# A change to a kernel

A Trainium2 kernel in Tile for eight cores. Each change is traced through the code before it is run; then its result is given, and at the end why.

## The inputs

From the reference program:

~~~python
kernel_name = 'mk_seq_postln_d1_jaxref_r8_3d908b'
~~~

The reference program's inputs, by name, type and shape, before any split over the cores:

~~~text
L0_attn_x: bfloat16 [4, 1024, 128]
L0_attn_ln_w: bfloat16 [128]
L0_attn_ln_b: bfloat16 [128]
L0_attn_W_in: bfloat16 [128, 512]
L0_attn_conv_w: bfloat16 [256, 1, 4]
L0_attn_conv_b: bfloat16 [256]
L0_attn_W_xproj: bfloat16 [256, 136]
L0_attn_W_dt: bfloat16 [8, 256]
L0_attn_b_dt: bfloat16 [256]
L0_attn_A_log: bfloat16 [256, 64]
L0_attn_D: bfloat16 [256]
L0_attn_W_out: bfloat16 [256, 128]
L0_ffn_router_w: bfloat16 [4, 128, 4]
L0_ffn_router_b: bfloat16 [4, 4]
L0_ffn_ln_g: bfloat16 [4, 4, 128]
L0_ffn_ln_b: bfloat16 [4, 4, 128]
L0_ffn_w1: bfloat16 [4, 4, 128, 512]
L0_ffn_b1: bfloat16 [4, 4, 512]
L0_ffn_w2: bfloat16 [4, 4, 512, 128]
L0_ffn_b2: bfloat16 [4, 4, 128]
~~~

## The kernel

This version passes the check below.

~~~python
from contextlib import ExitStack
import concourse.bass as bass
import concourse.tile as tile
from concourse import mybir
from concourse.replica_groups import get_cc_xor_peer_info
DT = mybir.dt
F32, BF = DT.float32, DT.bfloat16
ALU = mybir.AluOpType
AF = mybir.ActivationFunctionType
AX = mybir.AxisListType
PSUM = bass.MemoryType.PSUM
T = 1024
NW = 34
TP = 1056
EPS = 1e-5
P8 = ("core_a", "core_b")
L0 = "L0_attn_"
LF = "L0_ffn_"
def input_shard_spec():
    return {
        L0 + "x": (P8, None, None),
        L0 + "W_dt": (None, "hbm"),
        L0 + "b_dt": ("hbm",),
        L0 + "A_log": ("hbm", None),
        L0 + "D": ("hbm",),
        L0 + "W_out": ("hbm", None),
    }
def _bc(ap, dim, n):
    a = [list(d) for d in ap.ap]
    a.insert(dim, [0, n])
    return bass.AP(ap.tensor, ap.offset, a)
def _ap(ap, dims):
    return bass.AP(ap.tensor, ap.offset, [list(ap.ap[0])] + [list(d) for d in dims])
def kernel(tc, ins, outs):
    nc = tc.nc
    out = outs[0]
    i = {k[len(L0):] if k.startswith(L0) else k[len(LF):]: v for k, v in ins.items() if k.startswith(L0)}
    f = {k[len(LF):]: v for k, v in ins.items() if k.startswith(LF)}
    V, S, G, PE, SY = nc.vector, nc.scalar, nc.gpsimd, nc.tensor, nc.sync
    with ExitStack() as es:
        cst = es.enter_context(tc.tile_pool(name="cst", bufs=1))
        big = es.enter_context(tc.tile_pool(name="big", bufs=1))
        wk = es.enter_context(tc.tile_pool(name="wk", bufs=2))
        pid = nc.partition_id()
        h = pid % 2
        man = ExitStack()
        man.enter_context(tc.manual_schedule(engines={mybir.EngineType.PE, mybir.EngineType.Activation,
                                                      mybir.EngineType.DVE, mybir.EngineType.Pool}))
        x_sb = big.tile([128, 8, 128], BF, name="x_sb")
        xv = i["x"][0].rearrange("(t p) m -> p t m", p=128)
        wxi = big.tile([128, 2, 128], BF, name="wxi")
        wz = big.tile([128, 128], BF, name="wz")
        cw = big.tile([128, 2, 512], BF, name="cw")
        wx = big.tile([128, 2, 136], BF, name="wx")
        wdt = cst.tile([8, 128], BF, name="wdt")
        pp = cst.tile([128, 6], BF, name="pp")
        wout = big.tile([128, 128], BF, name="wout")
        alog = big.tile([128, 64], BF, name="alog")
        Win = i["W_in"]
        cwf = i["conv_w"].rearrange("d o k -> o (d k)")
        def col(eng, k, src):
            eng.dma_start(out=pp[:, k : k + 1], in_=src.rearrange("(d o) -> d o", o=1))
        offs = [h * 128, (1 - h) * 128]
        NL = "natural_log_exp_and_others"
        S.preload_act_table_set(NL)
        SY.dma_start(out=x_sb[:, 0:2], in_=xv[:, 0:2])
        SY.dma_start(out=cw[:, 0, :], in_=cwf[:, bass.ds(offs[0] * 4, 512)].broadcast_to([128, 512]))
        SY.dma_start(out=wxi[:, 0, :], in_=Win[:, bass.ds(offs[0], 128)])
        col(S, 0, i["ln_w"])
        col(S, 1, i["ln_b"])
        SY.dma_start(out=cw[:, 1, :], in_=cwf[:, bass.ds(offs[1] * 4, 512)].broadcast_to([128, 512]))
        SY.dma_start(out=wxi[:, 1, :], in_=Win[:, bass.ds(offs[1], 128)])
        col(SY, 4, i["conv_b"][bass.ds(offs[0], 128)])
        SY.dma_start(out=alog[:], in_=i["A_log"][:, :])
        col(SY, 5, i["conv_b"][bass.ds(offs[1], 128)])
        SY.dma_start(out=wx[:, 0, :], in_=i["W_xproj"][bass.ds(offs[0], 128), :])
        SY.dma_start(out=wx[:, 1, :], in_=i["W_xproj"][bass.ds(offs[1], 128), :])
        SY.dma_start(out=wdt[:], in_=i["W_dt"][:, :])
        col(SY, 2, i["b_dt"])
        SY.dma_start(out=x_sb[:, 2:8], in_=xv[:, 2:8])
        SY.dma_start(out=wz[:], in_=Win[:, bass.ds(h * 128 + 256, 128)])
        col(SY, 3, i["D"])
        SY.dma_start(out=wout[:], in_=i["W_out"][:, :])
        ones = cst.tile([128, 128], BF, name="ones")
        V.memset(ones[:], 1.0)
        ident = cst.tile([128, 128], BF, name="ident")
        G.affine_select(out=ident[:], in_=ones[:], pattern=[[-1, 128]], base=0, channel_multiplier=1,
                        compare_op=ALU.is_equal, fill=0.0)
        ec = cst.tile([128, 6], F32, name="ec")
        V.memset(ec[:], -0.5)
        epst = cst.tile([128, 1], F32, name="epst")
        V.memset(epst[:], EPS)
        u = big.tile([128, 2, TP], BF, name="u")
        sz = big.tile([128, T], BF, name="sz")
        dl = big.tile([128, TP], BF, name="dl")
        dtu = big.tile([128, TP], BF, name="dtu")
        Cb = big.tile([128, TP, 2], BF, name="Cb")
        yg1 = big.tile([128, TP], BF, name="yg1")
        xnT = big.tile([128, 3 + T], BF, name="xnT")
        V.memset(xnT[:, 0:3], 0.0)
        V.memset(u[:, :, T:], 0.0)
        V.memset(dl[:, T:], 0.0)
        V.memset(dtu[:, T:], 0.0)
        mj = cst.tile([128, 8], F32, name="mj")
        V.reduce_sum(mj[:], ident[:].rearrange("p (g a) -> p a g", a=8), axis=AX.X)
        mg = cst.tile([128, 8], F32, name="mg")
        V.reduce_sum(mg[:], ident[:].rearrange("p (d g a) -> p g d a", d=2, g=8), axis=AX.XY)
        mdh = cst.tile([128, 2], F32, name="mdh")
        V.reduce_sum(mdh[:], ident[:].rearrange("p (d a) -> p d a", d=2), axis=AX.X)
        i64 = cst.tile([128, 64], F32, name="i64")
        V.reduce_sum(i64[:], ident[:].rearrange("p (d r) -> p r d", d=2), axis=AX.X)
        ei = cst.tile([128, 64], F32, name="ei")
        V.memset(ei[:, 32:33], 0.0)
        V.tensor_copy(ei[:, 0:32], i64[:, 0:32])
        V.tensor_copy(ei[:, 33:64], i64[:, 32:63])
        mwq = cst.tile([128, 4], F32, name="mwq")
        V.reduce_sum(mwq[:], ei[:].rearrange("p (w t) -> p w t", t=16), axis=AX.X)
        mtf = cst.tile([128, 16], F32, name="mtf")
        V.reduce_sum(mtf[:], ei[:].rearrange("p (w t) -> p t w", t=16), axis=AX.X)
        mt = cst.tile([128, 16], BF, name="mt")
        V.tensor_copy(mt[:], mtf[:])
        ms1 = cst.tile([128, 1], F32, name="ms1")
        V.tensor_scalar(ms1[:], i64[:, 0:1], -1.0, 1.0, op0=ALU.mult, op1=ALU.add)
        mB0 = cst.tile([128, 4, 2], BF, name="mB0")
        mB1 = cst.tile([128, 4, 2], BF, name="mB1")
        xo = big.tile([128, 4, 128], BF, name="xo")
        snd = big.tile([128, 4, 128], BF, name="snd")
        rcv = big.tile([128, 4, 128], BF, name="rcv")
        res = big.tile([128, 4, 128], BF, name="res")
        every = big.tile([128, 8, 4, 128], BF, name="every")
        dA = [big.tile([128, 2, 64, 32], F32, name=f"dA{k}") for k in range(2)]
        for k in range(2):
            G.memset(dA[k][:, :, :, 0:1], 0.0)
        G.memset(every[:], 0.0)
        ps = es.enter_context(tc.tile_pool(name="ps", bufs=1, space=PSUM))
        st = big.tile([128, 8, 6], F32, name="st")
        mv = big.tile([128, 8, 2], F32, name="mv")
        rstd = big.tile([128, 8], F32, name="rstd")
        def ln_stats(t0, t1):
            for t in range(t0, t1):
                V.bn_stats(st[:, t, :], x_sb[:, t, :])
            for t in range(t0, t1):
                V.bn_aggr(mv[:, t, :], st[:, t, :])
        def ln_hat(t0, t1, E):
            xh = big.tile([128, t1 - t0, 128], BF, name=f"xh{t0}")
            for t in range(t0, t1):
                E.tensor_scalar(xh[:, t - t0, :], x_sb[:, t, :], mv[:, t, 0:1], rstd[:, t : t + 1], op0=ALU.subtract, op1=ALU.mult)
            return xh
        def ln_turn(t0, t1, xh, tag, act):
            pt = ps.tile([128, 128 * (t1 - t0)], BF, name="pt", tag=tag)
            for t in range(t1 - t0):
                PE.transpose(pt[:, t * 128 : t * 128 + 128], xh[:, t, :], ident[:])
            dst = xnT[:, 3 + t0 * 128 : 3 + t1 * 128]
            if act:
                S.activation(dst, pt[:], AF.Identity, bias=ppf[:, 1:2], scale=ppf[:, 0:1])
            else:
                V.tensor_scalar(dst, pt[:], ppf[:, 0:1], ppf[:, 1:2], op0=ALU.mult, op1=ALU.add)
        wck = big.tile([128, 2, 4, 128], BF, name="wck")
        def fold(eng, q):
            eng.tensor_tensor(wck[:, q], _bc(wxi[:, q, :], 1, 4), cw[:, q, :].rearrange("p (d k) -> p k d", k=4), ALU.mult)
        def conv(cs, q, tag):
            n = cs.stop - cs.start
            pc = ps.tile([128, n], F32, name="pc", tag=tag, bufs=2 if tag == "d" else 1)
            for k in range(4):
                PE.matmul(pc[:], wck[:, q, k, :], xnT[:, cs.start + k : cs.stop + k], start=k == 0, stop=k == 3)
            return S.activation(u[:, q, cs], pc[:], AF.Silu, bias=ppf[:, 4 + q : 5 + q])
        def gatez(cs, tag):
            pz = ps.tile([128, cs.stop - cs.start], F32, name="pz", tag=tag, bufs=2 if tag == "d" else 1)
            PE.matmul(pz[:], wz[:], xnT[:, 3 + cs.start : 3 + cs.stop], start=True, stop=True)
            S.activation(sz[:, cs], pz[:], AF.Silu)
        drs = {}
        def delta_low(cs, E):
            n = cs.stop - cs.start
            pr = ps.tile([8, n], F32, name="pr", tag="m")
            for q in range(2):
                PE.matmul(pr[:], wx[:, q, 0:8], u[:, q, cs], start=q == 0, stop=q == 1)
            dr = wk.tile([8, n], BF, name=f"dr{cs.start}", bufs=1)
            (V.tensor_copy if E is V else S.copy)(dr[:], pr[:])
            drs[cs.start] = dr
        def delta_soft(cs, E, tag):
            n = cs.stop - cs.start
            pd = ps.tile([128, n], F32, name="pd", tag=tag)
            PE.matmul(pd[:], wdt[:], drs[cs.start][:], start=True, stop=True)
            xx = wk.tile([128, n], F32, name="xx")
            ab = wk.tile([128, n], F32, name="ab")
            S.activation(ab[:], pd[:], AF.Abs, bias=ppf[:, 2:3])
            if E is not V:
                S.activation(xx[:], pd[:], AF.Relu, bias=ppf[:, 2:3])
            S.activation(ab[:], ab[:], AF.Exp, scale=-1.0)
            S.activation(ab[:], ab[:], AF.Ln, bias=1.0)
            if E is V:
                V.tensor_scalar(xx[:], pd[:], ppf[:, 2:3], 0.0, op0=ALU.add, op1=ALU.max)
            E.tensor_tensor(dl[:, cs], xx[:], ab[:], ALU.add)
            E.tensor_tensor(dtu[:, cs], dl[:, cs], u[:, 0, cs], ALU.mult)
        def cproj(cs, tag):
            pC = ps.tile([128, cs.stop - cs.start], F32, name="pC", tag=tag)
            for q in range(2):
                PE.matmul(pC[:], wcx[:, q, :], u[:, q, cs], start=q == 0, stop=q == 1)
            for d in range(2):
                S.copy(Cb[d * 64 : d * 64 + 64, cs, d], pC[d * 64 : d * 64 + 64, :])
        c0 = slice(0, 256)
        ln_stats(0, 2)
        S.activation(rstd[:, 0:2], mv[:, 0:2, 1], AF.Ln, bias=epst[:, 0:1])
        S.activation(rstd[:, 0:2], rstd[:, 0:2], AF.Exp, scale=-0.5)
        nA = big.tile([128, 64], F32, name="nA")
        S.activation(nA[:], alog[:], AF.Exp)
        S.preload_act_table(AF.Silu)
        fold(V, 0)
        ppf = cst.tile([128, 6], F32, name="ppf")
        V.tensor_copy(ppf[:, 0:2], pp[:, 0:2])
        xh0 = ln_hat(0, 2, V)
        ln_turn(0, 2, xh0, "u0", False)
        fold(V, 1)
        V.tensor_copy(ppf[:, 4:6], pp[:, 4:6])
        Aw = big.tile([128, 8, 128], BF, name="Aw")
        Ad = big.tile([128, 2, 64], BF, name="Ad")
        for d in range(2):
            G.tensor_scalar(Ad[:, d, :], nA[:], mdh[:, d : d + 1], -1.0, op0=ALU.mult, op1=ALU.mult)
        for g in range(8):
            G.tensor_scalar(Aw[:, g, :], Ad[:].rearrange("p d n -> p (d n)"), mg[:, g : g + 1], None, op0=ALU.mult)
        conv(c0, 0, "d")
        first_silu = conv(c0, 1, "d")
        S.preload_act_table_set(NL)
        mjb = cst.tile([128, 8, 62], BF, name="mjb")
        V.tensor_copy(mjb[:], _bc(mj[:], 2, 62))
        V.tensor_tensor(mB0[:], _bc(mwq[:], 2, 2), _bc(mdh[:], 1, 4), ALU.mult)
        V.tensor_copy(ppf[:, 2:3], pp[:, 2:3])
        V.tensor_scalar(mB1[:], mB0[:], ms1[:], None, op0=ALU.mult)
        delta_low(c0, V)
        ln_stats(2, 8)
        G.tensor_scalar(rstd[:, 2:8], mv[:, 2:8, 1], EPS, None, op0=ALU.add)
        G.tensor_tensor(rstd[:, 2:8], rstd[:, 2:8], ec[:], ALU.pow)
        delta_soft(c0, V, "u0")
        xh1 = ln_hat(2, 8, G)
        wcx = big.tile([128, 2, 128], BF, name="wcx")
        for q in range(2):
            G.tensor_copy(wcx[:, q].rearrange("p (d n) -> p d n", d=2), _bc(wx[:, q, 72:136], 1, 2))
        Dd = cst.tile([128, 2, 2, 64], BF, name="Dd")
        w1p = big.tile([128, 16, 512], BF, name="w1p")
        w2 = big.tile([128, 16, 4, 128], BF, name="w2")
        lgr = big.tile([32, 128], BF, name="lgr")
        b1r = big.tile([128, 512], BF, name="b1r")
        b2r = big.tile([128, 512], BF, name="b2r")
        rw = big.tile([128, 4, 4], BF, name="rw")
        rwf = big.tile([128, 4, 4], F32, name="rwf")
        rb = big.tile([1, 16], BF, name="rb")
        rbf = big.tile([1, 16], F32, name="rbf")
        onef = big.tile([1, 128], F32, name="onef")
        G.memset(onef[:], 1.0)
        lgf = big.tile([128, 2, 16], F32, name="lgf")
        tri = big.tile([128, 4, 4], F32, name="tri")
        identf = cst.tile([128, 128], F32, name="identf")
        id2 = cst.tile([128, 128], BF, name="id2")
        def bd_rows(cp):
            t0 = 62 * cp
            pb = ps.tile([128, 128], F32, name="pb", tag="m", bufs=1)
            for d in range(2):
                for q in range(2):
                    PE.matmul(pb[d * 64 : d * 64 + 64, 0:64], u[:, q, t0 : t0 + 64], wx[:, q, 8:72], start=q == 0, stop=q == 1)
            for d in range(2):
                PE.matmul(pb[d * 64 : d * 64 + 64, 64:128], dtu[:, t0 : t0 + 64], ident[:, d * 64 : d * 64 + 64], start=True, stop=True)
            bd = wk.tile([128, 128], BF, name="bd")
            S.copy(bd[:], pb[:])
            return bd
        def spread_delta(cp, E):
            t0 = 62 * cp
            dB = wk.tile([128, 8, 62], BF, name="dB")
            E.tensor_tensor(dB[:], _bc(dl[:, t0 + 1 : t0 + 63], 1, 8), mjb[:], ALU.mult)
            return dB
        def spread_bd(cp, bd, E1, E2):
            lB = wk.tile([128, 4, 2, 64], BF, name="lB", bufs=3)
            mB = mB0 if cp == 0 else mB1
            E1.tensor_tensor(lB[:].rearrange("p a b n -> p (a b) n"), _bc(bd[:, 0:64], 1, 8),
                             _bc(mB[:].rearrange("p a b -> p (a b)"), 2, 64), ALU.mult)
            rD = wk.tile([128, 64, 16], BF, name="rD", bufs=3)
            for a, b in ((0, 32), (32, 64)) if E2 is V else ((0, 64),):
                E2.tensor_tensor(rD[:, a:b], _bc(bd[:, 64 + a : 64 + b], 2, 16), _bc(mt[:], 1, b - a), ALU.mult)
            return lB, rD
        def decay(cp, g, dB):
            pa = ps.tile([128, 8, 64], F32, name="pa", tag="d", bufs=2)
            PE.matmul(pa[:, :, 0:62], Aw[:, g, :], dB[:], start=True, stop=True)
            return S.activation(dA[cp % 2][:, :, g * 8 : g * 8 + 8, 1:32].rearrange("p w j s -> p j w s"),
                         pa[:, :, 0:62].rearrange("p j (w s) -> p j w s", w=2), AF.Exp)
        NC = 17
        dBs, LR = {}, {}
        dBs[0] = spread_delta(0, V)
        bd0 = bd_rows(0)
        LR[0] = spread_bd(0, bd0, V, V)
        dBs[1] = spread_delta(1, V)
        for g in range(4):
            decay(0, g, dBs[0])
        bd1 = bd_rows(1)
        LR[1] = spread_bd(1, bd1, G, G)
        G.memset(rcv[:], 0.0)
        G.memset(Cb[0:64, :, 1:2], 0.0)
        G.memset(Cb[64:128, :, 0:1], 0.0)
        G.tensor_copy(ppf[:, 3:4], pp[:, 3:4])
        for d in range(2):
            for w in range(2):
                G.tensor_scalar(Dd[:, d, w, :], i64[:], ppf[:, 3:4], mdh[:, d : d + 1], op0=ALU.mult, op1=ALU.mult)
        late = []
        late.append(SY.dma_start(out=xo[:], in_=i["x"][0].rearrange("(t r p) m -> p t r m", p=128, r=2)[:, :, bass.ds(h, 1), :].rearrange("p t r m -> p t (r m)")))
        G.memset(b1r[:], 0.0)
        G.memset(b2r[:], 0.0)
        late.append(SY.dma_start(out=lgr[0:16], in_=f["ln_g"].rearrange("l e h -> (l e) h")))
        late.append(SY.dma_start(out=lgr[16:32], in_=f["ln_b"].rearrange("l e h -> (l e) h")))
        late.append(SY.dma_start(out=b1r[0:16], in_=f["b1"].rearrange("l e f -> (l e) f")))
        late.append(SY.dma_start(out=b2r[0:4], in_=f["b2"].rearrange("l e h -> l (e h)")))
        late.append(SY.dma_start(out=rw[:], in_=f["router_w"].rearrange("l h e -> h l e")))
        late.append(SY.dma_start(out=rb[:], in_=f["router_b"].rearrange("(o l) e -> o (l e)", o=1)))
        w1t = []
        for le in range(16):
            t = wk.tile([128, 512], BF, name="w1t", bufs=4)
            late.append(SY.dma_start(out=t[:], in_=f["w1"][le // 4, le % 4]))
            w1t.append(t)
            late.append(SY.dma_start(out=w2[:, le], in_=f["w2"][le // 4, le % 4].rearrange("(c f) h -> f c h", c=4)))
        for dm in late:
            tc.add_manual_dep(dm.ins, first_silu.ins.name, mybir.DependencyInfo(mybir.DependencyClass.Sync, mybir.DependencyReason.DATA), reason="late load")
        coll = es.enter_context(tc.collective(replica_groups=[list(range(8))], shared_outs=[rcv[:], every[:]], sems=8))
        def moe_consts():
            G.tensor_scalar(b1r[:], b1r[:], 1.0 / 128, None, op0=ALU.mult)
            G.tensor_copy(rwf[:], rw[:])
            G.tensor_copy(identf[:], ident[:])
            G.tensor_scalar(id2[:], ident[:], 2.0, None, op0=ALU.mult)
            G.memset(tri[:], 0.0)
            for e in range(1, 4):
                G.memset(tri[:, e, 0:e], 1e-30)
            G.tensor_copy(rbf[:], rb[:])
            pg = ps.tile([128, 32], BF, name="pg", tag="m")
            PE.transpose(pg[:], lgr[:], ident[0:32, 0:32])
            S.copy(lgf[:].rearrange("p a b -> p (a b)"), pg[:])
            G.tensor_tensor(lgf[:, 1], lgf[:, 1], lgf[:, 0], ALU.subtract)
            G.tensor_scalar(lgf[:, 1], lgf[:, 1], 1.0 / 128, None, op0=ALU.mult)
        lws = {}
        def moe_lw(le):
            lw = wk.tile([128, 128], BF, name="lw")
            G.tensor_scalar(lw[:], ident[:], lgf[:, 0, le : le + 1], lgf[:, 1, le : le + 1], op0=ALU.mult, op1=ALU.add)
            lws[le] = lw
        def moe_prep(le):
            pw = ps.tile([128, 512], F32, name="pw", tag="m")
            PE.matmul(pw[:], lws[le][:], w1t[le][:], start=True, stop=False)
            PE.matmul(pw[:], _ap(ident[:, le : le + 1], [(0, 128)]), b1r[:], start=False, stop=True)
            S.copy(w1p[:, le], pw[:])
        own = big.tile([128, 4, 128], F32, name="own")
        ygs = {}
        def gate(t, E):
            cs = slice(t * 256, t * 256 + 256)
            yg = wk.tile([128, 2, 128], BF, name="yg")
            E.tensor_tensor(yg[:].rearrange("p r m -> p (r m)"), yg1[:, cs], sz[:, cs], ALU.mult)
            ygs[t] = yg
        def send(t, E=None):
            yg = ygs[t]
            pq = ps.tile([128, 2, 128], F32, name="pq", tag="m")
            PE.matmul(pq[:, 0, :], yg[:, bass.ds(1 - h, 1), :].rearrange("p r m -> p (r m)"), wout[:], start=True, stop=True)
            PE.matmul(pq[:, 1, :], yg[:, bass.ds(h, 1), :].rearrange("p r m -> p (r m)"), wout[:], start=True, stop=False)
            PE.matmul(pq[:, 1, :], id2[:], xo[:, t, :], start=False, stop=True)
            cp = V.tensor_copy if E is V else S.copy
            cp(snd[:, t, :], pq[:, 0, :])
            cp(own[:, t, :], pq[:, 1, :])
            for arm in tc.SwitchCoreId([mybir.EngineType.Pool]):
                peer = get_cc_xor_peer_info(arm.logical, 1, node_id_4=arm.node_id_4)
                coll.remote_dma(rcv[:, t, :], snd[:, t, :], remote_sem=coll.sems[t], pid=peer.peer_pid,
                                routing_id=peer.peer_routing_id, dma_engine_mask=peer.peer_dma_mask)
                coll.wait_inc(coll.sems[t], bin(peer.peer_dma_mask).count("1"), acquire=[rcv[:, t, :]])
        x1 = big.tile([128, 4, 128], F32, name="x1")
        s6 = big.tile([128, 4, 6], F32, name="s6")
        m2 = big.tile([128, 4, 2], F32, name="m2")
        ra = big.tile([128, 4, 128], F32, name="ra")
        def norm1(t, E):
            E.tensor_tensor(ra[:, t, :], own[:, t, :], rcv[:, t, :], ALU.add)
        def norm2(t):
            V.bn_stats(s6[:, t, :], ra[:, t, :])
            V.bn_aggr(m2[:, t, :], s6[:, t, :])
        units = [(cp, w, jh) for cp in range(NC) for w in range(2 if cp < NC - 1 else 1) for jh in range(2)]
        hts, pus = {}, {}
        def drive(k):
            cp, w, jh = units[k]
            lB, rD = LR[cp]
            first = cp == 0 and w == 0
            pu = ps.tile([128, 32, 32], F32, name="pu", tag=f"u{jh}", bufs=1)
            for b in range(2):
                j0 = jh * 32 + b * 16
                for q in range(2):
                    PE.matmul(pu[:, b * 16 : b * 16 + 16, q * 16 : q * 16 + 16],
                              lB[:, w * 2 + q].rearrange("p d n -> p (d n)"), rD[:, j0 : j0 + 16, :],
                              start=q == 0, stop=q == 1 and first)
            if not first:
                for b in range(2):
                    j0 = jh * 32 + b * 16
                    src = hts[cp][:, 0, j0 : j0 + 16, 31] if w else hts[cp - 1][:, 1, j0 : j0 + 16, 31]
                    PE.matmul(pu[:, b * 16 : b * 16 + 16, 0], ident[:], src, start=False, stop=True)
            pus[k] = pu
        def scan(k):
            cp, w, jh = units[k]
            V.tensor_tensor_scan(hts[cp][:, w, jh * 32 : jh * 32 + 32, :].rearrange("p j s -> p (j s)"),
                                 dA[cp % 2][:, w, jh * 32 : jh * 32 + 32, :].rearrange("p j s -> p (j s)"),
                                 pus[k][:].rearrange("p j s -> p (j s)"), 0.0, ALU.mult, ALU.add)
        ENDS = (3, 4, 8, 12, 15, 16)
        pys = {"p": None, "p0": 0}
        def contract(cp, s0, s1, jh=None):
            nw = 2 if cp < NC - 1 else 1
            t0 = 62 * cp
            ht = hts[cp]
            if pys["p"] is None:
                pys["p"] = ps.tile([128, 4, 32, 2, 2], F32, name="py", tag="y", bufs=1)
                pys["p0"] = cp
                npair = min(e for e in ENDS if e >= cp) - cp + 1
                for w in range(nw):
                    for d in range(2):
                        PE.matmul(pys["p"][0 : 64 * nw, 0:npair, :, w, d], Dd[:, d, 0:nw, :].rearrange("p w j -> p (w j)"),
                                  _ap(u[:, 0, 62 * cp + 31 * w :], [(62, npair), (1, 32)]), start=w == 0 and d == 0, stop=False)
            py = pys["p"]
            j0, j1 = (0, 64 * nw) if jh is None else (jh * 32, jh * 32 + 32)
            for s in range(s0, s1):
                PE.matmul(py[j0:j1, cp - pys["p0"], s, 0:nw], _ap(ht[:, 0, j0, s:], [(32, j1 - j0)]),
                          _ap(Cb[:, t0 + s :, :], [(62, nw), (1, 2)]), start=False, stop=s == 31 and cp in ENDS)
        def evict(cp):
            nw = 2 if cp < NC - 1 else 1
            py, p0 = pys["p"], pys["p0"]
            npair = cp - p0 + 1
            tb = 62 * p0
            for w in range(nw):
                for d in range(2):
                    S.copy(_ap(yg1[d * 64 : d * 64 + 64, tb + 31 * w :], [(62, npair), (1, 32)]),
                           py[w * 64 : w * 64 + 64, 0:npair, :, w, d])
            pys["p"] = None
        c1, c2 = slice(256, 512), slice(512, 1024)
        def rest(step):
            if step == 0:
                ln_turn(2, 8, xh1, "y", True)
            elif step == 1:
                cproj(c0, "m")
                S.preload_act_table(AF.Silu)
            elif step == 2:
                for q in range(2):
                    conv(c1, q, "d")
            elif step == 3:
                for q in range(2):
                    conv(c2, q, "d")
            elif step == 5:
                delta_low(c1, G)
            elif step == 6:
                delta_soft(c1, G, "m")
            elif step == 10:
                cproj(c1, "m")
            elif step == 12:
                delta_low(c2, G)
            elif step == 14:
                delta_soft(c2, G, "m")
            elif step == 16:
                cproj(c2, "m")
        ms = es.enter_context(tc.tile_pool(name="ms", bufs=2))
        o = out.rearrange("b (t r p) m -> p t r b m", r=2, p=128)
        xs = [x1[:, t, :] for t in range(4)]
        st8, xT8, hh8, cm8 = {}, {}, {}, {}
        def rsqrt(m):
            r = ms.tile([128, 1], F32, name="r", bufs=8)
            G.tensor_scalar(r[:], m[:, 1:2], EPS, None, op0=ALU.add)
            G.tensor_tensor(r[:], r[:], ec[:, 0:1], ALU.pow)
            return r
        def stats(src):
            sb = ms.tile([128, 6], F32, name="sb", bufs=8)
            m = ms.tile([128, 2], F32, name="mm", bufs=8)
            V.bn_stats(sb[:], src)
            V.bn_aggr(m[:], sb[:])
            return m, rsqrt(m)
        def norm(dst, src, mr, E):
            E.tensor_scalar(dst, src, mr[0][:, 0:1], mr[1][:], op0=ALU.subtract, op1=ALU.mult)
        def norm3(t, E, n):
            m = m2[:, t, :]
            r = rsqrt(m)
            k = ms.tile([128, 1], F32, name="rk1", bufs=4)
            G.tensor_tensor(k[:], r[:], r[:], ALU.mult)
            G.tensor_tensor(k[:], k[:], m[:, 1:2], ALU.mult)
            G.tensor_scalar(k[:], k[:], EPS, None, op0=ALU.add)
            G.tensor_tensor(k[:], k[:], ec[:, 0:1], ALU.pow)
            G.tensor_tensor(k[:], k[:], r[:], ALU.mult)
            E.tensor_scalar(x1[:, t, :], ra[:, t, :], m[:, 0:1], r[:], op0=ALU.subtract, op1=ALU.mult)
            xh = ms.tile([128, 128], BF, name="xhm", bufs=4)
            E.tensor_scalar(xh[:], ra[:, t, :], m[:, 0:1], k[:], op0=ALU.subtract, op1=ALU.mult)
            hh8[n] = xh
            xin[n] = x1[:, t, :]
        TI = [0, 0, 0, 1, 0, 1, 1, 2, 1, 3, 2, 3, 2, 3, 2, 3]
        LI = [TI[:n].count(TI[n]) for n in range(16)]
        xin = {}
        def fA(n):
            xin[n] = xs[TI[n]]
            st8[n] = stats(xin[n])
        def fP(n, E=None):
            pf = ps.tile([128, 128], F32, name="pf", tag="m")
            PE.transpose(pf[:], xin[n], identf[:])
            xf = ms.tile([128, 128], F32, name="xf", bufs=3)
            (V.tensor_copy if E is V else S.copy)(xf[:], pf[:])
            cm8[n] = xf
        def fN(n, E=None):
            xh = ms.tile([128, 128], BF, name="xhm", bufs=4)
            norm(xh[:], xin[n], st8[n], E or V)
            hh8[n] = xh
        def fT(n, tag="y"):
            pt = ps.tile([128, 128], BF, name="ptm", tag=tag)
            PE.transpose(pt[:], hh8[n][:], ident[:])
            xT8[n] = pt
        def fX(n, act=False):
            xT = ms.tile([128, 128], BF, name="xT", bufs=3)
            if act:
                S.activation(xT[:], xT8[n][:], AF.Identity, bias=1.0)
            else:
                V.tensor_scalar(xT[:], xT8[n][:], 1.0, None, op0=ALU.add)
            xT8[n] = xT
        def fL(n):
            l = LI[n]
            pl = ps.tile([128, 4], F32, name="pl", tag="m")
            PE.matmul(pl[:], cm8[n][:], rwf[:, l, :], start=True, stop=False)
            PE.matmul(pl[:], onef[:], rbf[:, l * 4 : l * 4 + 4], start=False, stop=True)
            cm8[n] = pl
        def r_lo(n, E):
            lo = ms.tile([128, 4], F32, name="lo", bufs=4)
            if E is V:
                V.tensor_scalar(lo[:], cm8[n][:], 0.5, None, op0=ALU.mult)
            else:
                S.activation(lo[:], cm8[n][:], AF.Copy, scale=0.5)
            cm8[n] = {"lo": lo, "gt": ms.tile([128, 4, 4], F32, name="gt", bufs=3), "rk": ms.tile([128, 4], F32, name="rk", bufs=4),
                      "se": ms.tile([128, 4], F32, name="se", bufs=4), "mi": ms.tile([128, 4], F32, name="mi", bufs=4),
                      "th": ms.tile([128, 4], F32, name="th", bufs=4), "md": ms.tile([128, 1], F32, name="md", bufs=4)}
        def r_sub(n):
            c = cm8[n]
            V.tensor_tensor(c["gt"][:], _bc(c["lo"][:], 2, 4), _bc(c["lo"][:], 1, 4), ALU.subtract)
        def r_lt(n):
            c = cm8[n]
            V.tensor_tensor(c["gt"][:], c["gt"][:], tri[:], ALU.is_lt)
        def r_red(n):
            V.reduce_sum(cm8[n]["rk"][:], cm8[n]["gt"][:], axis=AX.X)
        def r_mid(n):
            c = cm8[n]
            V.scalar_tensor_tensor(c["mi"][:], c["rk"][:], 2.0, c["lo"][:], op0=ALU.is_lt, op1=ALU.mult, accum_out=c["md"][:])
        def r_sel(n):
            V.tensor_scalar(cm8[n]["se"][:], cm8[n]["rk"][:], 2.0, -0.5, op0=ALU.is_lt, op1=ALU.mult)
        def fR(n):
            c = cm8[n]
            lo, gt, rk, se, mi = (c[q] for q in ("lo", "gt", "rk", "se", "mi"))
            G.tensor_tensor(gt[:], _bc(lo[:], 2, 4), _bc(lo[:], 1, 4), ALU.subtract)
            G.tensor_tensor(gt[:], gt[:], tri[:], ALU.subtract)
            G.tensor_scalar(gt[:], gt[:], 0.0, None, op0=ALU.is_lt)
            G.tensor_tensor(gt[:, :, 0:2], gt[:, :, 0:2], gt[:, :, 2:4], ALU.add)
            G.tensor_tensor(rk[:], gt[:, :, 0], gt[:, :, 1], ALU.add)
            G.tensor_scalar(se[:], rk[:], 2.0, None, op0=ALU.is_lt)
            G.tensor_tensor(mi[:], se[:], lo[:], ALU.mult)
            G.tensor_tensor(mi[:, 0:2], mi[:, 0:2], mi[:, 2:4], ALU.add)
            G.tensor_tensor(c["md"][:], mi[:, 0:1], mi[:, 1:2], ALU.add)
            G.tensor_scalar(se[:], se[:], -0.5, None, op0=ALU.mult)
        def fH(n):
            c = cm8[n]
            S.activation(c["th"][:], c["lo"][:], AF.Tanh, bias=c["md"][:], scale=-2.0)
        def fC(n, onpool=False):
            c = cm8[n]
            cm = ms.tile([128, 4], F32, name="cm", bufs=4)
            if onpool:
                G.tensor_scalar(c["th"][:], c["th"][:], 1.0, None, op0=ALU.subtract)
                G.tensor_tensor(cm[:], c["th"][:], c["se"][:], ALU.mult)
            else:
                V.scalar_tensor_tensor(cm[:], c["th"][:], 1.0, c["se"][:], op0=ALU.subtract, op1=ALU.mult)
            cm8[n] = cm
        def up(n, part, early=False):
            l = LI[n]
            if part == 0:
                hh8[n] = ms.tile([128, 16, 128], BF, name="hh", bufs=3)
            c = 4 if early else 8
            for a in range(part * 8, part * 8 + 8, c):
                ph = ps.tile([128, c, 128], F32, name="ph", tag="d" if early else f"u{part}", bufs=2 if early else 1)
                for b in range(c):
                    fc = a + b
                    PE.matmul(ph[:, b, :], w1p[:, l * 4 + fc // 4, (fc % 4) * 128 : (fc % 4) * 128 + 128], xT8[n][:], start=True, stop=True)
                S.activation(hh8[n][:, a : a + c, :], ph[:], AF.Gelu)
        py8 = {}
        def down(n, half):
            l, hh = LI[n], hh8[n]
            py2 = ps.tile([128, 2, 128], F32, name="py2", tag="d", bufs=2)
            PE.matmul(py2[:].rearrange("p e m -> p (e m)"), _ap(ident[:, l : l + 1], [(0, 128)]), b2r[:, half * 256 : half * 256 + 256], start=True, stop=False)
            for b in range(2):
                e = half * 2 + b
                for c in range(4):
                    PE.matmul(py2[:, b, :], hh[:, e * 4 + c, :], w2[:, l * 4 + e, c, :], start=False, stop=b == 1 and c == 3)
            py8[n, half] = py2
        def comb(n, half):
            cm, x, py2 = cm8[n], xin[n], py8.pop((n, half))
            if half == 0:
                xn = ms.tile([128, 128], F32, name="xn", bufs=8)
                xs[TI[n]] = xn[:]
            xn = xs[TI[n]]
            for b in range(2):
                e = half * 2 + b
                V.scalar_tensor_tensor(xn, py2[:, b, :], cm[:, e : e + 1], x if e == 0 else xn, op0=ALU.mult, op1=ALU.add)
        yvs = {}
        def down_scan(n):
            cm = cm8[n]
            yv = ms.tile([128, 4, 128], BF, name="yv")
            for half in range(2):
                down(n, half)
                py2 = py8.pop((n, half))
                for b in range(2):
                    e = half * 2 + b
                    S.activation(yv[:, e, :], py2[:, b, :], AF.Identity, scale=cm[:, e : e + 1])
            yvs[n] = yv
        def sum_scan(n):
            yv = yvs[n]
            pv = ps.tile([128, 128], F32, name="pv", tag="m")
            for e in range(4):
                PE.matmul(pv[:], ident[:], yv[:, e, :], start=e == 0, stop=e == 3)
            xn = ms.tile([128, 128], F32, name="xn", bufs=8)
            S.copy(xn[:], pv[:])
            G.tensor_tensor(xn[:], xn[:], xin[n], ALU.add)
            xs[TI[n]] = xn[:]
        fins = {}
        def final_add(t, E):
            fin = ms.tile([128, 128], F32, name="fin", bufs=4)
            E.tensor_tensor(fin[:], xs[t], x1[:, t, :], ALU.add)
            fins[t] = fin
        def final_stats(t):
            fins[t] = (fins[t], stats(fins[t][:]))
        def final_send(t, E):
            fin, mr = fins[t]
            norm(res[:, t, :], fin[:], mr, E)
            for arm in tc.SwitchCoreId([mybir.EngineType.Pool]):
                rank = arm.logical % 8
                if rank:
                    peer = get_cc_xor_peer_info(arm.logical, rank, node_id_4=arm.node_id_4)
                    coll.remote_dma(every[:, rank, t, :], res[:, t, :], remote_sem=coll.sems[4 + t], pid=peer.peer_pid,
                                    routing_id=peer.peer_routing_id, dma_engine_mask=peer.peer_dma_mask)
                else:
                    inc = sum(bin(get_cc_xor_peer_info(arm.logical ^ k, k, node_id_4=arm.node_id_4).peer_dma_mask).count("1") for k in range(1, 8))
                    coll.wait_inc(coll.sems[4 + t], inc, acquire=[every[:, :, t, :]])
            SY.dma_start(out=o[:, t, 0, 0, :], in_=res[:, t, :])
            ev = every[:].rearrange("p (b r) t m -> p b r t m", r=2)
            SY.dma_start(out=o[:, t, 1, :, :], in_=ev[:, :, 1, t, :])
            SY.dma_start(out=o[:, t, 0, 1:, :], in_=ev[:, 1:, 0, t, :])
        tail = {}
        def at(k, fn):
            tail.setdefault(k, []).append(fn)
        first = {}
        def pre(k, fn):
            first.setdefault(k, []).append(fn)
        def scan_item(n, k0, b):
            if LI[n]:
                at(k0, lambda: fA(n))
                at(k0 + 1, lambda: fN(n, G))
                (pre if b else at)(k0 + 1 + b, lambda: fP(n))
                at(k0 + 2 + b, lambda: (fT(n, "m"), fX(n, True)))
            else:
                pre(k0 + 2 + b, lambda: fP(n))
                at(k0 + 2 + b, lambda: (fT(n, "m"), fX(n, True)))
            pre(k0 + 3 + b, lambda: (fL(n), r_lo(n, S)))
            at(k0 + 3 + b, lambda: fR(n))
            at(k0 + 5 + b, lambda: fC(n, True))
            at(k0 + 6 + b, lambda: down_scan(n))
            at(k0 + 7 + b, lambda: sum_scan(n))
        GELU = {34: [0], 42: [1], 50: [2], 51: [3], 58: [4], 59: [5]}
        for n, (k0, b) in enumerate(((30, 0), (38, 0), (46, 0), (46, 1), (54, 0), (54, 1))):
            scan_item(n, k0, b)
        at(62, lambda: final_add(0, G))
        at(63, lambda: final_stats(0))
        at(64, lambda: final_send(0, G))
        at(62, lambda: S.preload_act_table(AF.Gelu))
        at(62, lambda: fA(6))
        at(63, lambda: (fN(6, G), fP(6)))
        pre(64, lambda: fP(7))
        at(64, lambda: (fT(6, "m"), fX(6, True)))
        pre(65, lambda: (fL(6), r_lo(6, S), fT(7, "m"), fX(7, True)))
        at(65, lambda: (fR(6), fL(7), r_lo(7, S), fR(7)))
        hts[0] = wk.tile([128, 2, 64, 32], BF, name="ht", bufs=3)
        drive(0)
        for g in range(4, 8):
            decay(0, g, dBs[0])
        todo = {}
        preps = 0
        for k, (cp, w, jh) in enumerate(units):
            slot = k % 4
            if slot == 0 and cp + 1 < NC:
                hts[cp + 1] = wk.tile([128, 2, 64, 32], BF, name="ht", bufs=3)
            if k + 1 < len(units):
                drive(k + 1)
            scan(k)
            for fn in first.get(k, []):
                fn()
            gel = GELU.get(k, [])
            if cp == 0:
                if slot < 2:
                    for g in range(slot * 4, slot * 4 + 4):
                        decay(1, g, dBs[1])
                if slot == 1:
                    bd = bd_rows(2)
                    dBs[2] = spread_delta(2, G)
                    LR[2] = spread_bd(2, bd, G, G)
            else:
                if k == 4:
                    gatez(slice(0, 512), "d")
                    gatez(slice(512, 1024), "d")
                    S.preload_act_table_set(NL)
                for n in gel:
                    up(n, 0, True)
                if cp + 1 < NC:
                    busy = k - slot + 2 in GELU or cp + 1 == NC - 1
                    for g in ((slot * 4, slot * 4 + 1, slot * 4 + 2, slot * 4 + 3) if slot < 2 else ()) if busy else (slot * 2, slot * 2 + 1):
                        last_exp = decay(cp + 1, g, dBs[cp + 1])
                if cp < NC - 1:
                    contract(cp - 1, slot * 8, slot * 8 + 8)
                elif slot == 0:
                    contract(cp - 1, 0, 32)
                    evict(cp - 1)
                else:
                    contract(cp, 0, 32, 0)
                if slot == 1 and cp + 2 < NC:
                    bd = bd_rows(cp + 2)
                    dBs[cp + 2] = spread_delta(cp + 2, G)
                    LR[cp + 2] = spread_bd(cp + 2, bd, G, G)
                if slot == 0 and cp == 3:
                    moe_consts()
                    moe_lw(0)
                elif 4 <= cp and preps < 16:
                    moe_prep(preps)
                    preps += 1
                    if preps < 16:
                        moe_lw(preps)
                for n in gel:
                    up(n, 1, True)
                    if n < 6:
                        fH(n)
                        if k + 1 not in GELU:
                            S.preload_act_table_set(NL)
                if k + 1 in GELU and not gel:
                    S.preload_act_table(AF.Gelu)
            rest(k)
            for fn in todo.pop(k, []):
                fn()
            for fn in tail.get(k, []):
                fn()
            if 1 <= cp < NC - 1 and slot == 3 and cp - 1 in ENDS:
                evict(cp - 1)
                t = {4: 0, 8: 1, 12: 2}.get(cp - 1)
                if t is not None:
                    todo.setdefault(k + 1, []).append(lambda t=t: gate(t, G))
                    todo.setdefault(k + 2, []).append(lambda t=t: send(t))
                    todo.setdefault(k + 4, []).append(lambda t=t: norm1(t, G))
                    todo.setdefault(k + 6, []).append(lambda t=t: norm2(t))
                    todo.setdefault(k + 7, []).append(lambda t=t: norm3(t, G, TI.index(t)))
        contract(NC - 1, 0, 32, 1)
        evict(NC - 1)
        up(6, 0)
        gate(3, V)
        send(3, V)
        for n in range(6, 16):
            m = n + 1
            if n > 6:
                up(n, 0)
                r_lt(n) if n > 7 else None
            else:
                fH(n)
            up(n, 1)
            if 7 < m < 16:
                if LI[m]:
                    fA(m)
                fP(m)
            if n > 7:
                r_red(n)
                r_sel(n)
                r_mid(n)
            fH(n) if n > 6 else None
            down(n, 0)
            if 7 < m < 16:
                if LI[m]:
                    fN(m)
                fT(m)
                fX(m)
                fL(m)
            fC(n)
            comb(n, 0)
            if 7 < m < 16:
                r_lo(m, V)
            down(n, 1)
            comb(n, 1)
            if 7 < m < 16:
                r_sub(m)
            if LI[n] == 3:
                final_add(TI[n], V)
                final_stats(TI[n])
                final_send(TI[n], V)
            if n == 6:
                norm1(3, V)
                norm2(3)
            if n == 7:
                norm3(3, V, 9)
        man.close()
~~~

## The check

Each version is built for the chip and then run in the instruction-level simulator with its race detector on. The run must end, and the outputs must be finite and agree with the reference within bounds. A version can fail by a data race, a semaphore race, a deadlock, NaN or inf, wrong values, a read of memory that it has not written, or a refusal by the build. The simulator fills memory that was never written with NaN and refuses most reads of bytes that still belong to an earlier tile. Tile gives a tile its slot at its first write; tiles of one tag take their slots in the order in which the code first writes them, while other ready work may be reordered; a deadlock over slots is found when the kernel is built.

## Change 1, to the kernel above

~~~diff
--- before.py
+++ after.py
@@ -480,7 +480,7 @@
             E.tensor_scalar(xh[:], ra[:, t, :], m[:, 0:1], k[:], op0=ALU.subtract, op1=ALU.mult)
             hh8[n] = xh
             xin[n] = x1[:, t, :]
-        TI = [0, 0, 0, 1, 0, 1, 1, 2, 1, 3, 2, 3, 2, 3, 2, 3]
+        TI = [0, 1, 2, 0, 1, 3, 2, 0, 1, 3, 2, 0, 3, 1, 2, 3]
         LI = [TI[:n].count(TI[n]) for n in range(16)]
         xin = {}
         def fA(n):
@@ -590,26 +590,6 @@
             for b in range(2):
                 e = half * 2 + b
                 V.scalar_tensor_tensor(xn, py2[:, b, :], cm[:, e : e + 1], x if e == 0 else xn, op0=ALU.mult, op1=ALU.add)
-        yvs = {}
-        def down_scan(n):
-            cm = cm8[n]
-            yv = ms.tile([128, 4, 128], BF, name="yv")
-            for half in range(2):
-                down(n, half)
-                py2 = py8.pop((n, half))
-                for b in range(2):
-                    e = half * 2 + b
-                    S.activation(yv[:, e, :], py2[:, b, :], AF.Identity, scale=cm[:, e : e + 1])
-            yvs[n] = yv
-        def sum_scan(n):
-            yv = yvs[n]
-            pv = ps.tile([128, 128], F32, name="pv", tag="m")
-            for e in range(4):
-                PE.matmul(pv[:], ident[:], yv[:, e, :], start=e == 0, stop=e == 3)
-            xn = ms.tile([128, 128], F32, name="xn", bufs=8)
-            S.copy(xn[:], pv[:])
-            G.tensor_tensor(xn[:], xn[:], xin[n], ALU.add)
-            xs[TI[n]] = xn[:]
         fins = {}
         def final_add(t, E):
             fin = ms.tile([128, 128], F32, name="fin", bufs=4)
@@ -639,33 +619,16 @@
         first = {}
         def pre(k, fn):
             first.setdefault(k, []).append(fn)
-        def scan_item(n, k0, b):
-            if LI[n]:
-                at(k0, lambda: fA(n))
-                at(k0 + 1, lambda: fN(n, G))
-                (pre if b else at)(k0 + 1 + b, lambda: fP(n))
-                at(k0 + 2 + b, lambda: (fT(n, "m"), fX(n, True)))
-            else:
-                pre(k0 + 2 + b, lambda: fP(n))
-                at(k0 + 2 + b, lambda: (fT(n, "m"), fX(n, True)))
-            pre(k0 + 3 + b, lambda: (fL(n), r_lo(n, S)))
-            at(k0 + 3 + b, lambda: fR(n))
-            at(k0 + 5 + b, lambda: fC(n, True))
-            at(k0 + 6 + b, lambda: down_scan(n))
-            at(k0 + 7 + b, lambda: sum_scan(n))
-        GELU = {34: [0], 42: [1], 50: [2], 51: [3], 58: [4], 59: [5]}
-        for n, (k0, b) in enumerate(((30, 0), (38, 0), (46, 0), (46, 1), (54, 0), (54, 1))):
-            scan_item(n, k0, b)
-        at(62, lambda: final_add(0, G))
-        at(63, lambda: final_stats(0))
-        at(64, lambda: final_send(0, G))
-        at(62, lambda: S.preload_act_table(AF.Gelu))
-        at(62, lambda: fA(6))
-        at(63, lambda: (fN(6, G), fP(6)))
-        pre(64, lambda: fP(7))
-        at(64, lambda: (fT(6, "m"), fX(6, True)))
-        pre(65, lambda: (fL(6), r_lo(6, S), fT(7, "m"), fX(7, True)))
-        at(65, lambda: (fR(6), fL(7), r_lo(7, S), fR(7)))
+        GELU = {62: [0], 63: [1]}
+        for n, k0 in ((0, 48), (1, 52)):
+            pre(k0, lambda n=n: fP(n))
+            at(k0, lambda n=n: (fT(n, "m"), fX(n, True)))
+            pre(k0 + 1, lambda n=n: (fL(n), r_lo(n, S)))
+            at(k0 + 1, lambda n=n: fR(n))
+        at(63, lambda: fH(0))
+        at(64, lambda: (fH(1), fC(0, True), fC(1, True)))
+        pre(65, lambda: fP(2))
+        at(65, lambda: (fT(2, "m"), fX(2, True), down(0, 0), down(0, 1)))
         hts[0] = wk.tile([128, 2, 64, 32], BF, name="ht", bufs=3)
         drive(0)
         for g in range(4, 8):
@@ -698,7 +661,7 @@
                 for n in gel:
                     up(n, 0, True)
                 if cp + 1 < NC:
-                    busy = k - slot + 2 in GELU or cp + 1 == NC - 1
+                    busy = cp + 1 == NC - 1
                     for g in ((slot * 4, slot * 4 + 1, slot * 4 + 2, slot * 4 + 3) if slot < 2 else ()) if busy else (slot * 2, slot * 2 + 1):
                         last_exp = decay(cp + 1, g, dBs[cp + 1])
                 if cp < NC - 1:
@@ -715,17 +678,13 @@
                 if slot == 0 and cp == 3:
                     moe_consts()
                     moe_lw(0)
-                elif 4 <= cp and preps < 16:
+                elif slot % 2 == 0 and 4 <= cp and preps < 16:
                     moe_prep(preps)
                     preps += 1
                     if preps < 16:
                         moe_lw(preps)
                 for n in gel:
                     up(n, 1, True)
-                    if n < 6:
-                        fH(n)
-                        if k + 1 not in GELU:
-                            S.preload_act_table_set(NL)
                 if k + 1 in GELU and not gel:
                     S.preload_act_table(AF.Gelu)
             rest(k)
@@ -744,48 +703,67 @@
                     todo.setdefault(k + 7, []).append(lambda t=t: norm3(t, G, TI.index(t)))
         contract(NC - 1, 0, 32, 1)
         evict(NC - 1)
-        up(6, 0)
+        def nxt(n):
+            q = [m for m in range(n + 1, 16) if TI[m] == TI[n]]
+            return q[0] if q else None
+        comb(0, 0)
+        comb(0, 1)
+        fA(3)
+        fL(2)
+        down(1, 0)
         gate(3, V)
         send(3, V)
-        for n in range(6, 16):
+        r_lo(2, V)
+        down(1, 1)
+        for n in range(2, 17):
             m = n + 1
-            if n > 6:
-                up(n, 0)
-                r_lt(n) if n > 7 else None
-            else:
-                fH(n)
-            up(n, 1)
-            if 7 < m < 16:
-                if LI[m]:
-                    fA(m)
-                fP(m)
-            if n > 7:
-                r_red(n)
-                r_sel(n)
-                r_mid(n)
-            fH(n) if n > 6 else None
-            down(n, 0)
-            if 7 < m < 16:
-                if LI[m]:
-                    fN(m)
-                fT(m)
-                fX(m)
-                fL(m)
-            fC(n)
-            comb(n, 0)
-            if 7 < m < 16:
-                r_lo(m, V)
-            down(n, 1)
-            comb(n, 1)
-            if 7 < m < 16:
-                r_sub(m)
-            if LI[n] == 3:
-                final_add(TI[n], V)
-                final_stats(TI[n])
-                final_send(TI[n], V)
-            if n == 6:
+            if n == 3:
                 norm1(3, V)
                 norm2(3)
-            if n == 7:
-                norm3(3, V, 9)
+            if n == 4:
+                norm3(3, V, 5)
+            if m < 16 and m != 5:
+                fN(m)
+            if n < 16:
+                up(n, 0)
+            if m < 16:
+                fT(m)
+                fP(m)
+                fX(m)
+            if n < 16:
+                fH(n) if n > 2 else None
+                up(n, 1)
+                fC(n) if n > 2 else None
+            if n > 2:
+                down(n - 1, 0)
+            if m < 16:
+                fL(m)
+            comb(n - 1, 0)
+            if n > 2:
+                down(n - 1, 1)
+            if n == 2:
+                r_sub(2)
+                r_lt(2)
+                r_red(2)
+                r_sel(2)
+                r_mid(2)
+                fH(2)
+                fC(2)
+            if m < 16:
+                r_lo(m, V)
+            comb(n - 1, 1)
+            q = nxt(n - 1)
+            if m < 16:
+                r_sub(m)
+            if q:
+                fA(q)
+            if m < 16:
+                r_lt(m)
+                r_red(m)
+                r_sel(m)
+                r_mid(m)
+            if LI[n - 1] == 3:
+                final_add(TI[n - 1], V)
+                final_stats(TI[n - 1])
+                final_send(TI[n - 1], V)
         man.close()
~~~

### Trace

1. The diff, hunk by hunk.
 - `TI` is reordered; `LI`, `xin` and every `TI.index(t)` follow it.
 - `down_scan` and `sum_scan` are removed, and with them the `yv` tile and a `pv` tile in PSUM tag "m".
 - `scan_item` and its schedule are replaced: items 0 and 1 are prepared at k=48..53, `GELU = {62: [0], 63: [1]}`, and fP/fT/fX of item 2 plus `down(0, 0)`, `down(0, 1)` run at k=65.
 - `busy` loses its GELU term.
 - `moe_prep` runs only on even slots.
 - The in-loop `fH` and the table reload are removed.
 - The tail is rewritten as a pipeline over n=2..16, with a prologue that touches PSUM tags "m", "d", "y", "u0" and "u1".

2. TI by hand. Item (t, l): 0 (0,0), 1 (1,0), 2 (2,0), 3 (0,1), 4 (1,1), 5 (3,0), 6 (2,1), 7 (0,2), 8 (1,2), 9 (3,1), 10 (2,2), 11 (0,3), 12 (3,2), 13 (1,3), 14 (2,3), 15 (3,3). Each t appears four times, with l rising 0..3. `norm3(3, V, 5)` matches `TI.index(3)` = 5, and the skip `m != 5` matches too, since norm3 makes that `xhm`.

3. Are the xin and hh8 entries set before items 0, 1 and 2 are used? `evict` runs at slot 3 with cp-1 = 4, 8, 12, so k = 23, 39, 55. norm3 follows at k+7 = 30, 46, 62. `fP(0)` is at 48, `fP(1)` at 52 and `fP(2)` at 65, all later. The `xhm` tag has 4 buffers; norm3 writes three of them before `fN(3)`. Data order closes here.

4. moe_prep pace. Even slots from cp=4 give two per cp, so prep 15 comes at cp=11, slot 2 (k=46). The first `up` is at k=62. `w1t` has 4 buffers, each freed by its own prep, and its loads sit on SY, which does not hold back the PE queue. At k=46 `moe_lw(16)` is not called, because of `if preps < 16`. Nothing is short.

5. Activation tables. The last decays belong to cp+1 = 16, where `busy` is true: slots 0 and 1 of cp=15, that is k=60 and 61, four g each. `S.preload_act_table(AF.Gelu)` fires at k=61, after those decays. From k=62 on the ScalarE work is Gelu, Tanh, copies and Identity; rsqrt is on GpSimd with `ALU.pow`. No Exp is left after the switch.

6. Loop-side PSUM. At 48, `fP(0)` takes "m" and S copies it out; then `ptm` takes "m" and S reads it in `fX`; at 49, `pl` takes "m" and `r_lo(n, S)` reads it at once. Each "m" tile is drained before the next is written. At 62 and 63, `ph` takes the two "d" slots, each drained by Gelu. At 65, `down(0, 0)` and `down(0, 1)` take the two "d" slots and hold them until `comb(0, 0)` and `comb(0, 1)` on VectorE. Those combs come first in the tail, and their `cm` was made by `fC(0, True)` at 64. No cycle in the loop.

7. Now the prologue, in code order:
 - `comb(0, 0)`, `comb(0, 1)`, `fA(3)`: VectorE and GpSimd.
 - `fL(2)`: `pl = ps.tile([128, 4], F32, name="pl", tag="m")`, two matmuls, then `cm8[n] = pl`. No reader yet.
 - `down(1, 0)`: takes the "d" slot freed by comb(0, 0).
 - `gate(3, V)`: VectorE multiply.
 - `send(3, V)`: `pq = ps.tile([128, 2, 128], F32, name="pq", tag="m")`, PE matmuls, then `cp = V.tensor_copy if E is V else S.copy` and two VectorE copies from pq.
 - `r_lo(2, V)`: the reader of pl, `V.tensor_scalar(lo[:], cm8[n][:], 0.5, None, op0=ALU.mult)`.

8. How many slots has tag "m"? The pool is `tc.tile_pool(name="ps", bufs=1, space=PSUM)`, and neither `pl` nor `pq` gives bufs; `pb` on the same tag says `bufs=1`. Could there be a second slot? The bank sum is "d" 2 + "m" 1 + "u0" 2 + "u1" 2 + "y" 1 = 8, and the Trainium skill on PSUM gives 8 banks of 2 KiB per partition. So "m" has exactly one.

9. Follow the waits. The first matmul into pq needs the "m" slot, still held by pl(2). pl(2) is released after its last reader, `r_lo(2, V)`. In VectorE's code order that instruction stands behind `cp(snd[:, t, :], pq[:, 0, :])` and `cp(own[:, t, :], pq[:, 1, :])`, and those two need the pq matmuls. The cycle: pq matmul waits for pl's release, which waits for r_lo(2), which waits behind the snd copy on VectorE, which waits for the pq matmul.

10. Could something break the cycle?
 - Another reader of pl(2) in place of r_lo? `cm8[2]` is read as pl only by r_lo, and the k=65 entries for item 2 do not call it.
 - Could VectorE take r_lo ahead of the copies? `tc.manual_schedule(engines={... DVE ...})` opened near the top covers the tail, as `man.close()` is the last line; PE and DVE thus take the written order. The Trainium skill on TensorE states that the VectorE queue is strict FIFO, so nothing reorders it later.
 - Could pq be written before pl? Tiles of one tag are first written in code order, and fL(2) comes first.
 Nothing breaks it.

11. The rest, briefly. In the n=2 trip `fT(3)` uses "y", free after evict. `fP(3)` uses "m", drained by S.copy, and `fL(3)` follows with `r_lo(3, V)` before any other "m" tile. The "d" slots alternate down and comb. For n=16, `up` and everything under `m < 16` are skipped and only item 15 is finished. `fA(q)` precedes `fN(q)` for each q: item 4 at n=2, item 6 at n=3, item 7 at n=4. No second fault is seen.

12. Weighing. The only fault found is the slot cycle of tag "m" between `fL(2)`, `send(3, V)` and `r_lo(2, V)`. It holds on every schedule that keeps the written order on PE and DVE, and a cycle over slots is met when the kernel is built, ahead of any numeric check. What remains uncertain is how strictly `manual_schedule` fixes the VectorE order, as its body is not printed. The forecast is a deadlock.

Verdict before the run: it deadlocks (chance of passing: 7 in 100).

### Result

The version deadlocked.

~~~text
concourse.bass_interp.DeadlockException: Deadlock detected!
Tile pq_5722 (needed by I-5723, InstMatmult from kernel.py::354) is waiting for a slot of tag 'm' of pool 'ps' (bufs=1); all of that tag's slots are held by pl_5707.
If the tiles on a line above must be live at the same time, raise bufs= for their tag or give some of them another tag.
Core 0, ins I-5724, InstMatmult from kernel.py::355 deadlocked waiting for instruction I-5723, InstMatmult from kernel.py::354 to start in instruction I-5724
Core 0, ins I-5725, InstMatmult from kernel.py::356 deadlocked waiting for instruction I-5724, InstMatmult from kernel.py::355 to start in instruction I-5725
Core 0, ins I-5725, InstMatmult from kernel.py::356 deadlocked waiting for instruction I-5723, InstMatmult from kernel.py::354 to start in instruction I-5725
Core 0, ins I-5726, InstTensorCopy from kernel.py::358 deadlocked waiting for instruction I-5723, InstMatmult from kernel.py::354 to complete in instruction I-5726
Core 0, ins I-5726, InstTensorCopy from kernel.py::358 deadlocked waiting for instruction I-5725, InstMatmult from kernel.py::356 to complete in instruction I-5726
Core 0, ins I-5727, InstTensorCopy from kernel.py::359 deadlocked waiting for instruction I-5725, InstMatmult from kernel.py::356 to complete in instruction I-5727
Core 0, ins I-5727, InstTensorCopy from kernel.py::359 deadlocked waiting for instruction I-5726, InstTensorCopy from kernel.py::358 to start in instruction I-5727
Core 0, ins I-5728, BassTileSwitchBlock from kernel.py::360 deadlocked waiting for instruction I-5726, InstTensorCopy from kernel.py::358 to complete in instruction I-5728
Core 0, ins I-6754, InstTensorScalarPtr from kernel.py::519 deadlocked waiting for instruction I-5727, InstTensorCopy from kernel.py::359 to start in instruction I-6754
Core 0, ins I-6762, InstMatmult from kernel.py::578 deadlocked waiting for inst
~~~

## Trying a fix

Step 9 has this fault. The message confirms it: pq_5722, needed by I-5723, waits for tag 'm' (bufs=1) held by pl_5707, while copies I-5726 and I-5727 wait for the pq matmuls. The reader `r_lo(2, V)` must precede `send(3, V)` in VectorE's order.

~~~diff
--- before.py
+++ after.py
@@ -711,8 +711,8 @@
         fA(3)
         fL(2)
+        r_lo(2, V)
         down(1, 0)
         gate(3, V)
         send(3, V)
-        r_lo(2, V)
         down(1, 1)
         for n in range(2, 17):
~~~

`r_lo(2, V)` then needs only the `fL(2)` matmuls, so pl is released before pq asks for the slot. No tile or bank is added. In the later trips each `pl` is read before the next `fP`, and each pair of "d" tiles is combined before reuse. Buffer counts of `xT`, `hh`, `lo`, `cm` and `xn` cover their lifetimes. What remains is a second fault in the rewritten tail that the deadlock hid. Chance of passing: 88 in 100.

The patched version passed the check.

The pass confirms that reading `pl` before `send(3, V)` removes the slot cycle, and that nothing hidden behind it fails the check; the patched version was not run on a chip. The patch cures the fault for the check and keeps the change's new item order and pipeline. It adds one order: `gate(3, V)` now stands behind a VectorE read that waits for `fL(2)`. It is not the only way out, although the try says that the reader must precede `send(3, V)`: by the code, writing `fL(2)` after `send(3, V)` would also leave `pl` out of the way of `pq`. That was not run.

## Why change 1 failed

The deciding rule, from the code and the message, is that a slot's release must not stand, on a fixed-order queue, behind work that needs that slot. Before the change `send(3, V)` was safe because the last `pl` written ahead of it, from `fL(7)`, was read at once by `r_lo(7, S)` at k=65.

On a chip. The build stops while the instructions are being ordered, so no program exists and nothing reaches a chip.

The trace in hindsight. Step 9 decided it, with steps 8 and 10 beneath it.

Step 1 is false in "a prologue that touches PSUM tags "m", "d", "y", "u0" and "u1"": the prologue lines use "m" (`fL`, `send`) and "d" (`down`); the other three are used by the loop after it. Nothing rested on this.

Step 12's doubt, "how strictly `manual_schedule` fixes the VectorE order", is settled by I-6754, the `r_lo(2, V)` instruction, waiting for I-5727 to start; step 10 had relied on that unprinted body. Step 11's finding of no second fault agrees with the pass of the patched version, which keeps that loop.

To carry over. When work is interleaved in a fixed engine order, check for each tile that its last reader does not stand, on its queue, behind an instruction that waits for the tile which takes over its slot. With one slot that is the tag's next tile; with more slots it can be a later one.
